# Per-parity completion semaphores for the output stores in the final layernorm stage of a raw Bass attention and mixture-of-experts layer

A Trainium2 kernel in raw Bass, reviewed for correctness before it was run.

## The reference

~~~python
import numpy as np
import jax
import jax.numpy as jnp
def _softmax(x, axis=-1):
    return jax.nn.softmax(x, axis=axis)
def _gelu(x):
    return jax.nn.gelu(x, approximate=True)
def _silu(x):
    return jax.nn.silu(x)
def _sigmoid(x):
    return jax.nn.sigmoid(x)
def _layernorm(x, axis=-1, eps=1e-05):
    m = jnp.mean(x, axis=axis, keepdims=True)
    v = jnp.var(x, axis=axis, keepdims=True)
    return (x - m) / jnp.sqrt(v + eps)
def _scatter_add(tgt, idx, src, axis=0):
    return tgt.at[idx].add(src)
def _segment_sum(src, seg, n):
    return jax.ops.segment_sum(src, seg, n)
kernel_name = 'mk_seq_postln_d1_jaxref_r8_1c47c1'
def setup_inputs(seed: int=0):
    np.random.seed(seed)
    _w = jnp.asarray
    def _L0_attn_setup():
        import jax, jax.numpy as jnp
        import numpy as np
        NUM_HEADS = 16
        WINDOW_SIZE = 32
        key = jax.random.key(seed)
        ks = jax.random.split(key, 5)
        B, S, H = (2, 256, 128)
        scale = 0.02
        return {'x': jax.random.normal(ks[0], (B, S, H), dtype=jnp.float32), 'Wq': jax.random.normal(ks[1], (H, H), dtype=jnp.float32) * scale, 'bq': jnp.zeros((H,), dtype=jnp.float32), 'Wk': jax.random.normal(ks[2], (H, H), dtype=jnp.float32) * scale, 'bk': jnp.zeros((H,), dtype=jnp.float32), 'Wv': jax.random.normal(ks[3], (H, H), dtype=jnp.float32) * scale, 'bv': jnp.zeros((H,), dtype=jnp.float32), 'Wo': jax.random.normal(ks[4], (H, H), dtype=jnp.float32) * scale, 'bo': jnp.zeros((H,), dtype=jnp.float32)}
    _L0_attn_in = _L0_attn_setup()
    def _L0_ffn_setup():
        import jax, jax.numpy as jnp
        import numpy as np
        D = 128
        H = 512
        E = 8
        TOPK = 2
        CAP_F = 1.25
        key = jax.random.key(seed)
        ks = jax.random.split(key, 6)
        sc = 0.02
        return {'x': jax.random.normal(ks[0], (4, 256, D), jnp.float32), 'Wg': jax.random.normal(ks[1], (D, E), jnp.float32) * sc, 'bg': jnp.zeros((E,), jnp.float32), 'W1': jax.random.normal(ks[2], (E, D, H), jnp.float32) * sc, 'W2': jax.random.normal(ks[3], (E, D, H), jnp.float32) * sc, 'W3': jax.random.normal(ks[4], (E, H, D), jnp.float32) * sc}
    _L0_ffn_in = _L0_ffn_setup()
    _d = {'L0_attn_x': _L0_attn_in['x'], 'L0_attn_Wq': _L0_attn_in['Wq'], 'L0_attn_bq': _L0_attn_in['bq'], 'L0_attn_Wk': _L0_attn_in['Wk'], 'L0_attn_bk': _L0_attn_in['bk'], 'L0_attn_Wv': _L0_attn_in['Wv'], 'L0_attn_bv': _L0_attn_in['bv'], 'L0_attn_Wo': _L0_attn_in['Wo'], 'L0_attn_bo': _L0_attn_in['bo'], 'L0_ffn_Wg': _L0_ffn_in['Wg'], 'L0_ffn_bg': _L0_ffn_in['bg'], 'L0_ffn_W1': _L0_ffn_in['W1'], 'L0_ffn_W2': _L0_ffn_in['W2'], 'L0_ffn_W3': _L0_ffn_in['W3']}
    _x0 = _d['L0_attn_x']
    _d['L0_attn_x'] = jax.random.normal(jax.random.fold_in(jax.random.key(seed), 1), (4, 512, 128), dtype=_x0.dtype)
    del _x0
    return _d
def reference(L0_attn_x, L0_attn_Wq, L0_attn_bq, L0_attn_Wk, L0_attn_bk, L0_attn_Wv, L0_attn_bv, L0_attn_Wo, L0_attn_bo, L0_ffn_Wg, L0_ffn_bg, L0_ffn_W1, L0_ffn_W2, L0_ffn_W3):
    def _L0_attn_ref(x, Wq, bq, Wk, bk, Wv, bv, Wo, bo):
        import jax, jax.numpy as jnp
        import numpy as np
        NUM_HEADS = 16
        WINDOW_SIZE = 32
        B, S, Hs = x.shape
        nh = NUM_HEADS
        hd = Hs // nh
        half_w = WINDOW_SIZE // 2
        q = (x @ Wq + bq).reshape(B, S, nh, hd)
        k = (x @ Wk + bk).reshape(B, S, nh, hd)
        v = (x @ Wv + bv).reshape(B, S, nh, hd)
        scores = jnp.einsum('bqhd,bkhd->bhqk', q, k) / jnp.sqrt(jnp.asarray(hd, x.dtype))
        idx = jnp.arange(S)
        band = jnp.abs(idx[:, None] - idx[None, :]) <= half_w
        scores = jnp.where(band[None, None, :, :], scores, -jnp.inf)
        attn = jax.nn.softmax(scores, axis=-1)
        out = jnp.einsum('bhqk,bkhd->bqhd', attn, v).reshape(B, S, Hs)
        return out @ Wo + bo
    def _L0_ffn_ref(x, Wg, bg, W1, W2, W3):
        import jax, jax.numpy as jnp
        import numpy as np
        D = 128
        H = 512
        E = 8
        TOPK = 2
        CAP_F = 1.25
        b, s, d = x.shape
        xt = x.reshape(-1, d)
        T = xt.shape[0]
        capacity = int(T / E * CAP_F)
        gate_logits = xt @ Wg + bg
        top_v, top_i = jax.lax.top_k(gate_logits, TOPK)
        expert_label = jax.nn.one_hot(top_i, E, dtype=xt.dtype).sum(axis=1)
        seq = jnp.cumsum(expert_label, axis=0) * expert_label
        valid = (seq > 0) & (seq <= capacity)
        slot = (seq - 1.0).astype(jnp.int32)
        flat_idx = jnp.where(valid, jnp.arange(E, dtype=jnp.int32)[None, :] * capacity + slot, E * capacity)
        src = jnp.broadcast_to(xt[:, None, :], (T, E, d)).reshape(-1, d)
        buf = jnp.zeros((E * capacity + 1, d), xt.dtype).at[flat_idx.reshape(-1)].set(src)
        disp = buf[:-1].reshape(E, capacity, d)
        h = jax.nn.silu(jnp.einsum('ecd,edh->ech', disp, W1)) * jnp.einsum('ecd,edh->ech', disp, W2)
        out = jnp.einsum('ech,ehd->ecd', h, W3)
        out_flat = jnp.concatenate([out.reshape(E * capacity, d), jnp.zeros((1, d), xt.dtype)], axis=0)
        all_expert_output = out_flat[flat_idx]
        sel = jnp.take_along_axis(all_expert_output, top_i[:, :, None], axis=1)
        routing_w = jax.nn.softmax(top_v, axis=-1)
        y = (routing_w[:, :, None] * sel).sum(axis=1)
        return y.reshape(b, s, d)
    x = L0_attn_x
    x = _layernorm(x + _L0_attn_ref(x, L0_attn_Wq, L0_attn_bq, L0_attn_Wk, L0_attn_bk, L0_attn_Wv, L0_attn_bv, L0_attn_Wo, L0_attn_bo), axis=-1)
    x = _layernorm(x + _L0_ffn_ref(x, L0_ffn_Wg, L0_ffn_bg, L0_ffn_W1, L0_ffn_W2, L0_ffn_W3), axis=-1)
    return x
_drawn_inputs = setup_inputs
def setup_inputs(seed=0):
    import zlib
    import numpy as np
    out = dict(_drawn_inputs(seed))
    spreads = {'L0_attn_bq': (0.0, 0.8),
     'L0_attn_bk': (0.0, 0.8),
     'L0_attn_bv': (0.0, 0.379),
     'L0_attn_bo': (0.0, 0.1),
     'L0_ffn_bg': (0.0, 0.8)}
    factors = {'L0_attn_Wq': 8.0,
     'L0_attn_Wk': 8.0,
     'L0_attn_Wv': 6.36,
     'L0_ffn_Wg': 8.0,
     'L0_ffn_W1': 8.0,
     'L0_ffn_W2': 8.0,
     'L0_ffn_W3': 8.0}
    for name, (base, spread) in spreads.items():
        noise = np.random.default_rng([zlib.crc32(name.encode()), seed]).standard_normal(out[name].shape)
        drawn = base * np.exp(spread * noise) if base else spread * noise
        out[name] = jnp.asarray(drawn.astype(out[name].dtype))
    for name, factor in factors.items():
        out[name] = (out[name] * factor).astype(out[name].dtype)
    return out
~~~

## The kernel before

This version failed with a semaphore race:

~~~text
SemaphoreRace: DVE (I-2579) waits for semaphore $173 stored >= 16, which can be met by Activation (I-1277) (incremented it to 16) and also by Activation (I-1279) (incremented it to 32): on hardware the wait may pass after either.
~~~

Parts that the change does not touch are left out, as marked.

~~~python
from contextlib import ExitStack
import numpy as np
import concourse.bass as bass
from concourse import mybir
ALU = mybir.AluOpType
ACT = mybir.ActivationFunctionType
AX = mybir.AxisListType.X
F32 = mybir.dt.float32
F32R = mybir.dt.float32r
FP16 = mybir.dt.float16
BF16 = mybir.dt.bfloat16
I32 = mybir.dt.int32
P = 128
B, S, D = 4, 512, 128
T = B * S
NT = T // P
NH, HD = 16, 8
HG, NG = 4, 4
HALF = 16
QB, KW = 32, 64
UB = 8
UT = UB * QB
NU = T // UT
PAIRS = [(0, 2), (1, 3), (4, 6), (5, 7)]
SP = S + 2 * HALF
NTERM = 3
KR = NTERM * HG * HD
OC = 2 * HG * HD + 2
E, H, CAP = 8, 512, 320
HC = H // P
ROW = D + 2
TR = S // P
ROUNDS = NU + 3
BIG = -1.0e30
SCALE = float(HD) ** -0.5
EPS = 1e-5
# ... lines 37 to 76 left out
def layer_kernel(nc, x, Wq, bq, Wk, bk, Wv, bv, Wo, bo, Wg, bg, W1, W2, W3,
                 c_ident, c_identb, c_mask, c_onehot, c_aux, c_tri, c_merge, c_vx, c_small, c_disp, out):
    x_d = x.rearrange("b (t p) d -> b p t d", p=P)
    out_d = out.rearrange("b (t p) d -> b p t d", p=P)
    disp = nc.dram_tensor("dispatched", [E * CAP + 2 * T, ROW], F32).ap()
    back = nc.dram_tensor("returned", [2 * T + E * CAP, D], F32).ap()
# ... lines 83 to 93 left out
    with ExitStack() as ctx:
        def sem(name):
            return ctx.enter_context(nc.semaphore(name))
        def sb(name, shape, dt, c=ctx):
            return c.enter_context(nc.sbuf_tensor(name, shape, dt))
        def ps(name, dt=F32):
            return ctx.enter_context(nc.psum_tensor(name, [P, 512], dt))
# ... lines 101 to 151 left out
        lg = sb("lg", [P, TR, E], F32, actx)
        tmp = sb("tmp", [P, TR, E], F32, actx)
        pick = sb("pick", [P, 2, TR, E], F32, actx)
        top = sb("top", [P, 2, TR], F32, actx)
        pos = sb("pos", [P, 2, TR], F32, actx)
        label = sb("label", [P, TR, E], BF16, actx)
        seq = sb("seq", [P, TR, E], F32, actx)
        base = sb("base", [P, E], F32, actx)
        slot = sb("slot", [P, 2, TR], F32, actx)
        flat = sb("flat", [P, 2, TR], F32, actx)
        valid = sb("valid", [P, 2, TR], F32, actx)
        gap = sb("gap", [P, TR], F32, actx)
        egap = sb("egap", [P, TR], F32, actx)
        wgt = sb("wgt", [P, 2, TR], F32, actx)
        index = sb("index", [P, 2, TR], I32, actx)
        zero = sb("zero", [P, 1024], F32, actx)
        actx.close()
        ectx = ExitStack()
        xe = sb("xe", [P, 3, 3, ROW], F32, ectx)
        xeT_hi = sb("xeT_hi", [P, 2, CAP], F32R, ectx)
        xeT_lo = sb("xeT_lo", [P, 2, CAP], F32R, ectx)
        gate = sb("gate", [P, 2, CAP], F32, ectx)
        h32 = sb("h32", [P, 2, CAP], F32, ectx)
        h_hi = sb("h_hi", [P, 4, CAP], F32R, ectx)
        h_lo = sb("h_lo", [P, 4, CAP], F32R, ectx)
        yT = sb("yT", [P, 2, CAP], F32, ectx)
        ye = sb("ye", [P, 2, 3, D], F32, ectx)
        ret = sb("ret", [P, 3, 3], I32, ectx)
        y01 = sb("y01", [P, 2, 2, TR, D], F32, ectx)
        z = sb("z", [P, 2, TR, D], F32, ectx)
        zo = sb("zo", [P, 2, TR, D], F32, ectx)
        ectx.close()
        s_bank = [ps("s_bank0"), ps("s_bank1")]
        t_bank = [ps("t_bank0"), ps("t_bank1")]
        o_bank = [ps("o_bank0"), ps("o_bank1")]
        m_bank = [ps("m_bank0"), ps("m_bank1")]
        def mb(use):
            return m_bank[spare[use] % 2]
        def count(*use):
            return spare[use] + 1
        x_in = [sem(f"x_in{b}") for b in range(B)]
        wp_in, consts_in, tables_in, wg_in, mT_rows_in = map(sem, ("wp_in", "consts_in", "tables_in", "wg_in", "mT_rows_in"))
        zeroed, dram_set = sem("zeroed"), sem("dram_set")
        wp_split_hi, wp_split = sem("wp_split_hi"), sem("wp_split")
        spare_filled, spare_free = sem("spare_filled"), sem("spare_free")
        xT_hi_done = sem("xT_hi_done")
        qk_hi_done = sem("qk_hi_done")
        q3_in, k3_in = sem("q3_in"), sem("k3_in")
        qx_done = sem("qx_done")
        vx_hi_done = sem("vx_hi_done")
        s_filled, s_maxed = sem("s_filled"), sem("s_maxed")
        nmax_hi, nmax_split = sem("nmax_hi"), sem("nmax_split")
        t_filled, p32_done, p_hi_done, p_lo_done = map(sem, ("t_filled", "p32_done", "p_hi_done", "p_lo_done"))
        o_filled, o32_done, o_hi_done, o_lo_done = map(sem, ("o_filled", "o32_done", "o_hi_done", "o_lo_done"))
        at_hi_done = sem("at_hi_done")
        bo_added = sem("bo_added")
        var_done, rstd_done, x2_done, x2b_done = map(sem, ("var_done", "rstd_done", "x2_done", "x2b_done"))
        gap_done, egap_done, label_done = map(sem, ("gap_done", "egap_done", "label_done"))
        rows_done, sent = sem("rows_done"), [sem(f"sent{i}") for i in range(2)]
        w_in = [sem(f"w_in{i}") for i in range(3)]
        w_hi_done, w_split = sem("w_hi_done"), sem("w_split")
        xe_in = [sem(f"xe_in{i}") for i in range(3)]
        xeT_filled, xeT_hi_done, xeT_split = map(sem, ("xeT_filled", "xeT_hi_done", "xeT_split"))
        ab_filled, gate_done, h_done, h_hi_done, h_split = map(sem, ("ab_filled", "gate_done", "h_done", "h_hi_done", "h_split"))
        w3_done, yT_done, yb_filled, ye_done, ret_done = map(sem, ("w3_done", "yT_done", "yb_filled", "ye_done", "ret_done"))
        returned = [sem("returned_even"), sem("returned_odd")]
        y_in = [sem("y_in0"), sem("y_in1")]
        fin_var, fin_rstd, fin_done = sem("fin_var"), sem("fin_rstd"), sem("fin_done")
        stored = sem("stored")
        chain = sem("vector_chain")
        block = ctx.enter_context(nc.Block())
        @block.sync
        def _(sp):
            sp.dma_start(x_sb[:, 0:TR, :], x_d[0]).then_inc(x_in[0], 16)
            for i, w in enumerate((Wq, Wk, Wv, Wo)):
                sp.dma_start(p32[:, 0, i * D:(i + 1) * D], w).then_inc(wp_in, 16)
            for t, src in ((ident[:], c_ident), (small[:], c_small), (identb[:], c_identb),
                           (vx_hi[:, 0].rearrange("p a c -> p (a c)"), c_vx),
                           (vx_hi[:, 1].rearrange("p a c -> p (a c)"), c_vx),
                           (mask[:], c_mask), (onehot[:], c_onehot),
                           (merge[:], c_merge), (tri[:], c_tri),
                           (bias[:, 0:1], bq.rearrange("(a b) -> a b", b=1)),
                           (bias[:, 1:2], bk.rearrange("(a b) -> a b", b=1)),
                           (bias[:, 2:3], bv.rearrange("(a b) -> a b", b=1))):
                sp.dma_start(t, src).then_inc(consts_in, 16)
            for i in range(2):
                sp.dma_start(mT[64:96, i, :], c_onehot).then_inc(mT_rows_in, 16)
            sp.dma_start(aux[:].rearrange("p a b c d -> p (a b c d)"), c_aux).then_inc(tables_in, 16)
            sp.dma_start(wg[:], Wg).then_inc(tables_in, 16)
            sp.dma_start(bo_row[:], bo.partition_broadcast(P)).then_inc(tables_in, 16)
            sp.dma_start(bg_row[:], bg.partition_broadcast(P)).then_inc(tables_in, 16)
            for b in range(1, B):
                sp.dma_start(x_sb[:, b * TR:(b + 1) * TR, :], x_d[b]).then_inc(x_in[b], 16)
            def w_load(n):
                e, part = divmod(n, 3)
                if n >= 3:
                    sp.wait_ge(w_split, n - 2)
                dst, src = w_raw[:, n % 3, :], (W1, W2, W3)[part][e]
                if part == 2:
                    dst, src = dst.rearrange("p (c d) -> p c d", c=HC), src.rearrange("(c p) d -> p c d", p=P)
                sp.dma_start(dst, src).then_inc(w_in[part], 16)
            for u in range(NU):
                if u % 2 == 0:
                    b = u // 2
                    for i, dst in enumerate((q3, k3)):
                        sp.wait_ge(spare_free, count("qk"[i], b))
                        if i == 0 and b >= 1:
                            sp.wait_ge(qx_done, HG * 2 * b)
                        if i == 1 and b >= 2:
                            sp.wait_ge(s_filled, 8 * (b - 1))
                            sp.wait_ge(t_filled, 8 * (b - 1))
                        for g in range(NG):
                            rows = slice(32 * g, 32 * g + 32)
                            for term in range(NTERM):
                                part = qk_lo if term == 1 + i else qk_hi
                                to = (q3[32 * term:32 * term + 32, g, :] if i == 0 else
                                      k3[32 * term:32 * term + 32, b % 2, g, HALF:HALF + S])
                                sp.dma_start(to, part[rows, i, :]).then_inc((q3_in, k3_in)[i], 16)
                if u == 0:
                    sp.dma_start(disp[0:E * CAP, :], c_disp).then_inc(dram_set, 16)
                    sp.wait_ge(zeroed, 1)
                    for i in range(2 * T * D // (P * 1024)):
                        rows = 1024 * P // D
                        sp.dma_start(back[i * rows:(i + 1) * rows, :].rearrange("(p r) d -> p (r d)", p=P),
                                     zero[:]).then_inc(dram_set, 16)
                for i in range(3):
                    w_load(3 * u + i)
            for e in range(E):
                if e == 0:
                    for i in range(2):
                        sp.wait_ge(sent[i], 16 * TR * 2 * 2)
                if e >= 3:
                    sp.wait_ge(ye_done, 3 * (e - 2))
                    sp.wait_ge(ret_done, 2 * (e - 2))
                rows = disp[e * CAP:(e + 1) * CAP, :]
                sp.dma_start(xe[:, e % 3, 0:2, :], rows[0:256, :].rearrange("(j p) d -> p j d", p=P)).then_inc(xe_in[e % 3], 16)
                sp.dma_start(xe[0:64, e % 3, 2, :], rows[256:CAP, :]).then_inc(xe_in[e % 3], 16)
            for i in range(2):
                sp.wait_ge(returned[i], 48 * E // 2)
            for b in range(B):
                if b >= 2:
                    sp.wait_ge(fin_done, TR * (b - 1))
                for i in range(2):
                    src = back[i * T + b * S:i * T + (b + 1) * S, :].rearrange("(t p) d -> p t d", p=P)
                    sp.dma_start(y01[:, b % 2, i], src).then_inc(y_in[b % 2], 16)
            sp.wait_ge(stored, 16 * B)
        @block.gpsimd
        def _(gp):
            gp.memset(zero[:], 0.0).then_inc(zeroed, 1)
            gp.memset(mhalf[:], -0.5).then_inc(zeroed, 1)
            gp.memset(ones[:], 1.0).then_inc(zeroed, 1)
            gp.memset(base[:], 0.0).then_inc(zeroed, 1)
            for t in (xT_hi, xT_lo):
                for i in range(2):
                    gp.memset(t[:, i, 0:HALF], 0.0).then_inc(zeroed, 1)
                    gp.memset(t[:, i, HALF + S:SP], 0.0).then_inc(zeroed, 1)
            for i in range(2):
                gp.memset(k3[:, i, :, 0:HALF], 0.0).then_inc(zeroed, 1)
                gp.memset(k3[:, i, :, HALF + S:SP], 0.0).then_inc(zeroed, 1)
            gp.memset(vx_lo[:], 0.0).then_inc(zeroed, 1)
            def w_split_third(n):
                e, part = divmod(n, 3)
                gp.wait_ge(w_in[part], 16 * (e + 1))
                cols = slice(part * H, (part + 1) * H)
                gp.tensor_copy(w_hi[:, e, cols], w_raw[:, n % 3, :]).then_inc(w_hi_done, 1)
                gp.wait_ge(w_hi_done, n + 1)
                gp.tensor_tensor(w_lo[:, e, cols], w_raw[:, n % 3, :], w_hi[:, e, cols].bitcast(F32),
                                 ALU.subtract).then_inc(w_split, 1)
            def o_low(n):
                j = n % 4
                gp.wait_ge(o_hi_done, n + 1)
                gp.tensor_tensor(o_lo[:, j].rearrange("p s (g c) -> p s g c", g=NG),
                                 o32[:, n % 2, :].rearrange("p (g s c) -> p s g c", g=NG, s=2),
                                 o_hi[:, j].rearrange("p s (g c) -> p s g c", g=NG),
                                 ALU.subtract).then_inc(o_lo_done, 1)
            for u in range(ROUNDS):
                if u < NU:
                    if u == 0:
                        gp.wait_ge(consts_in, 16 * 12)
                    gp.wait_ge(q3_in, 16 * 12 * (u // 2 + 1))
                    if u >= 2:
                        gp.wait_ge(t_filled, 4 * (u - 1))
                    src = q3[:, :, (u % 2) * UT:(u % 2 + 1) * UT].rearrange("p g (b q) -> p g b q", b=UB)
                    for h in range(HG):
                        gp.tensor_scalar(qx[:, u % 2, :, :, h * QB:(h + 1) * QB], src, small[0:KR, 4 + h:5 + h],
                                         1.0, ALU.mult, ALU.mult).then_inc(qx_done, 1)
                if u == 0:
                    gp.wait_ge(tables_in, 16 * 4)
                if u < NU and u % 2 == 0:
                    b = u // 2
                    gp.wait_ge(spare_filled, count("xT", b))
                    xb = x_sb[:, b * TR:(b + 1) * TR, :]
                    gp.tensor_tensor(xb, xb, bo_row[:].unsqueeze(1).to_broadcast([P, TR, D]), ALU.add).then_inc(bo_added, 1)
                for j in range(4):
                    if 1 <= u <= NU and j < 3:
                        w_split_third(3 * (u - 1) + j)
                    if 1 <= u <= NU and j >= 1:
                        o_low(4 * (u - 1) + j - 1)
                    for what, i in after_step(u, j):
                        if what == "WO":
                            gp.wait_ge(var_done, i + 1)
                            gp.tensor_tensor(rstd[:, 0:2], vareps[:, 0:2], mhalf[:, 0:2], ALU.pow).then_inc(rstd_done, 1)
                        if what == "RK":
                            if i == 0:
                                gp.wait_ge(dram_set, 16 * 5)
                            gp.wait_ge(rows_done, i + 1)
                            for t in range(TR):
                                for k in range(2):
                                    rows = x2a[:, i * TR + t, :] if k == 0 else x2b[:, t, :]
                                    gp.indirect_dma_start(
                                        disp, bass.IndirectOffsetOnAxis(ap=index[:, k, t:t + 1], axis=0),
                                        rows, None).then_inc(sent[i % 2], 16)
                if 1 <= u <= NU:
                    o_low(4 * (u - 1) + 3)
# ... lines 366 to 377 left out
        def _(act):
# ... lines 379 to 390 left out
                    if u % 2 == 0:
                        b = u // 2
                        act.wait_ge(spare_filled, count("xT", b))
                        act.activation(xT_hi[:, b % 2, HALF:HALF + S], mb(("xT", b))[:, :], ACT.Copy).then_inc(xT_hi_done, 1)
                        for i, what in enumerate("qk"):
                            act.wait_ge(spare_filled, count(what, b))
                            if b >= 1:
                                act.wait_ge((q3_in, k3_in)[i], 16 * 12 * b)
                            act.activation(qk_hi[:, i, :], mb((what, b))[:, :], ACT.Identity,
                                           bias=bias[:, i:i + 1]).then_inc(qk_hi_done, 1)
                    act.wait_ge(spare_filled, count("V", u))
                    v = mb(("V", u))[:, :].rearrange("p (a c) -> p a c", c=32)
                    act.activation(vx_hi[0:64, u % 2, :, 0:32], v[0:64], ACT.Copy).then_inc(vx_hi_done, 1)
                    act.activation(vx_hi[64:128, u % 2, :, 32:64], v[64:128], ACT.Copy).then_inc(vx_hi_done, 1)
                for j in range(4):
                    if 1 <= u <= NU:
                        n = 4 * (u - 1) + j
                        act.wait_ge(t_filled, n + 1)
                        if n >= 2:
                            act.wait_ge(p_lo_done, n - 1)
                            act.wait_ge(o_filled, n - 1)
                        if n == 0:
                            act.wait_ge(wp_split, 1)
                        act.activation(p32[:, n % 2, :], t_bank[n % 2][:, :], ACT.Exp, scale=SCALE).then_inc(p32_done, 1)
                        act.activation(p_hi[:, n % 2, :], t_bank[n % 2][:, :], ACT.Exp, scale=SCALE).then_inc(p_hi_done, 1)
                        if j >= 1:
                            o_high(n - 1)
                    for what, i in after_step(u, j):
                        if what == "AT":
                            act.wait_ge(spare_filled, count(what, i))
                            act.activation(at_hi[:], mb((what, i))[:, 0:UT], ACT.Identity, bias=bias[:, 2:3]).then_inc(at_hi_done, 1)
                        if what == "copy":
                            act.wait_ge(x2_done, 4 * i + 4)
                            if i >= 1:
                                act.wait_ge(sent[(i - 1) % 2], 16 * TR * 2 * ((i - 1) // 2 + 1))
                            act.activation(x2b[:, :, 0:D], x2a[:, i * TR:(i + 1) * TR, 0:D], ACT.Copy).then_inc(x2b_done, 1)
                        if what == "LG":
                            act.wait_ge(gap_done, i + 1)
                            act.activation(egap[:], gap[:], ACT.Exp).then_inc(egap_done, 1)
                if 1 <= u <= NU:
                    o_high(4 * (u - 1) + 3)
            def expert_in(e):
                act.wait_ge(xeT_filled, e + 1)
                act.activation(xeT_hi[:, e % 2, :], m_bank[0][:, 0:CAP], ACT.Copy).then_inc(xeT_hi_done, 1)
            def expert_out(e):
                act.wait_ge(w3_done, HC * (e + 1))
                if e >= 2:
                    act.wait_ge(yb_filled, e - 1)
                act.activation(yT[:, e % 2, :], o_bank[e % 2][:, 0:CAP], ACT.Copy).then_inc(yT_done, 1)
            expert_in(0)
            for m in range(HC * E + 4):
                if m < HC * E:
                    act.wait_ge(ab_filled, m + 1)
                    if m >= 2:
                        act.wait_ge(h_done, m - 1)
                    act.activation(gate[:, m % 2, :], s_bank[m % 2][:, 0:CAP], ACT.Silu).then_inc(gate_done, 1)
                if 1 <= m <= HC * E:
                    k = m - 1
                    act.wait_ge(h_done, k + 1)
                    if k >= 4:
                        act.wait_ge(w3_done, k - 3)
                    act.activation(h_hi[:, k % 4, :], h32[:, k % 2, :], ACT.Copy).then_inc(h_hi_done, 1)
                if m % HC == 3 and m // HC + 1 < E:
                    expert_in(m // HC + 1)
                if m % HC == 2 and m >= HC:
                    expert_out(m // HC - 1)
            for b in range(B):
                act.wait_ge(fin_done, TR * (b + 1))
                act.dma_start(out_d[b], zo[:, b % 2]).then_inc(stored, 16)
        @block.vector
        def _(ve):
            steps = [0]
            def link(ins):
                steps[0] += 1
                ins.then_inc(chain, 1)
                ve.wait_ge(chain, steps[0])
            ve.wait_ge(wp_split_hi, 1)
            ve.tensor_tensor(wp_lo[:].rearrange("p a b -> p (a b)"), p32[:, 0, :],
                             wp_hi[:].rearrange("p a b -> p (a b)"), ALU.subtract).then_inc(wp_split, 1)
            ve.wait_ge(consts_in, 16 * 12)
            ve.wait_ge(zeroed, 17)
            def low_p(n):
                ve.wait_ge(p_hi_done, n + 1)
                if n >= 2:
                    ve.wait_ge(o_filled, n - 1)
                ve.tensor_tensor(p_lo[:, n % 2, :], p32[:, n % 2, :], p_hi[:, n % 2, :],
                                 ALU.subtract).then_inc(p_lo_done, 1)
            def normalise(n):
                ve.wait_ge(o_filled, n + 1)
                o = o_bank[n % 2][:, 0:NG * OC].rearrange("p (g c) -> p g c", g=NG)
                link(ve.reciprocal(rden[:], o[:, :, 64:66]))
                link(ve.tensor_tensor(rmask[:], rden[:].unsqueeze(3).to_broadcast([P, NG, 2, HG]),
                                      small[:, 0:4].unsqueeze(1).unsqueeze(1).to_broadcast([P, NG, 2, HG]), ALU.mult))
                if n >= 2:
                    ve.wait_ge(o_lo_done, n - 1)
                ve.tensor_tensor(o32[:, n % 2, :].rearrange("p (g a c) -> p g a c", g=NG, a=8),
                                 o[:, :, 0:64].rearrange("p g (a c) -> p g a c", a=8),
                                 rmask[:].rearrange("p g s h -> p g (s h)").unsqueeze(3).to_broadcast([P, NG, 8, HD]),
                                 ALU.mult).then_inc(o32_done, 1)
            def route(b):
                ve.wait_ge(spare_filled, count("LG", b))
                ve.tensor_tensor(lg[:], mb(("LG", b))[:, 0:TR * E].rearrange("p (t e) -> p t e", e=E),
                                 bg_row[:].unsqueeze(1).to_broadcast([P, TR, E]), ALU.add).then_inc(spare_free, 1)
                ve.wait_ge(spare_free, count("LG", b))
                rev = small[:, 8:16].unsqueeze(1).to_broadcast([P, TR, E])
                for k in range(2):
                    link(ve.tensor_reduce(top[:, k, :], lg[:], AX, ALU.max))
                    link(ve.tensor_tensor(tmp[:], lg[:], top[:, k, :].unsqueeze(2).to_broadcast([P, TR, E]), ALU.is_equal))
                    link(ve.tensor_tensor(tmp[:], tmp[:], rev, ALU.mult))
                    link(ve.tensor_reduce(pos[:, k, :], tmp[:], AX, ALU.max))
                    link(ve.tensor_tensor(pick[:, k], pos[:, k, :].unsqueeze(2).to_broadcast([P, TR, E]), rev, ALU.is_equal))
                    if k == 0:
                        link(ve.scalar_tensor_tensor(out=lg[:], in0=pick[:, 0], scalar=-3.0e38, in1=lg[:],
                                                     op0=ALU.mult, op1=ALU.add))
                ve.tensor_tensor(label[:], pick[:, 0], pick[:, 1], ALU.add).then_inc(label_done, 1)
                ve.tensor_tensor(gap[:], top[:, 1, :], top[:, 0, :], ALU.subtract).then_inc(gap_done, 1)
            def place(b):
                ve.wait_ge(spare_filled, count("RK", b))
                m = mb(("RK", b))
                link(ve.tensor_tensor(seq[:], m[:, 0:TR * E].rearrange("p (t e) -> p t e", e=E),
                                      base[:].unsqueeze(1).to_broadcast([P, TR, E]), ALU.add))
                ve.tensor_tensor(base[:], m[:, TR * E:TR * E + E], base[:], ALU.add).then_inc(spare_free, 1)
                for k in range(2):
                    link(ve.tensor_tensor(tmp[:], seq[:], pick[:, k], ALU.mult))
                    link(ve.tensor_reduce(slot[:, k, :], tmp[:], AX, ALU.add))
                link(ve.tensor_scalar(flat[:], pos[:], -float(CAP), float(E * CAP - 1), ALU.mult, ALU.add))
                link(ve.tensor_tensor(flat[:], flat[:], slot[:], ALU.add))
                link(ve.tensor_scalar(valid[:], slot[:], float(CAP), None, ALU.is_le))
                tok = small[:, 16 + b * TR:16 + (b + 1) * TR]
                for k in range(2):
                    link(ve.tensor_scalar(slot[:, k, :], tok, float(E * CAP + k * T), None, ALU.add))
                link(ve.tensor_tensor(flat[:], flat[:], slot[:], ALU.subtract))
                link(ve.tensor_tensor(flat[:], flat[:], valid[:], ALU.mult))
                if b >= 1:
                    ve.wait_ge(sent[(b - 1) % 2], 16 * TR * 2 * ((b - 1) // 2 + 1))
                link(ve.tensor_tensor(index[:], flat[:], slot[:], ALU.add))
                ve.wait_ge(egap_done, b + 1)
# ... lines 528 to 580 left out
                            ve.tensor_copy(x2T[:], mb((what, i))[:, :]).then_inc(spare_free, 1)
                        if what == "LG":
                            route(i)
                        if what == "RK":
                            place(i)
                        if what == "norm":
                            ve.wait_ge(rstd_done, i + 1)
                            for t in range(2):
                                ve.tensor_scalar(x2a[:, 2 * i + t, 0:D], res[:, t, :], mv[:, t, 0:1], rstd[:, t:t + 1],
                                                 ALU.subtract, ALU.mult).then_inc(x2_done, 1)
                            ve.wait_ge(x2_done, 2 * i + 2)
                if u < NU:
                    ve.wait_ge(s_maxed, 4 * u + 4)
                    ve.tensor_copy(nmax2[:, 0, :], nmax[:, u % 2, :]).then_inc(nmax_hi, 1)
                    ve.wait_ge(nmax_hi, u + 1)
                    ve.tensor_tensor(nmax2[:, 1, :], nmax[:, u % 2, :], nmax2[:, 0, :], ALU.subtract).then_inc(nmax_split, 1)
                if 1 <= u <= NU:
                    normalise(4 * (u - 1) + 3)
                if u < NU:
                    ve.wait_ge(spare_filled, count("mT", u))
                    ve.tensor_copy(mT[0:64, u % 2, :], mb(("mT", u))[0:64, 0:64].bitcast(BF16)).then_inc(spare_free, 1)
            def expert_in(e):
                ve.wait_ge(xeT_hi_done, e + 1)
                ve.tensor_tensor(xeT_lo[:, e % 2, :], m_bank[0][:, 0:CAP], xeT_hi[:, e % 2, :].bitcast(F32),
                                 ALU.subtract).then_inc(xeT_split, 1)
                if e >= 3:
                    ve.wait_ge(returned[(e - 3) % 2], 48 * ((e - 3) // 2 + 1))
                ve.wait_ge(xe_in[e % 3], 32 * (e // 3 + 1))
                ve.tensor_copy(ret[:, e % 3, 0:2], xe[:, e % 3, 0:2, D + 1]).then_inc(ret_done, 1)
                ve.tensor_copy(ret[0:64, e % 3, 2:3], xe[0:64, e % 3, 2, D + 1:D + 2]).then_inc(ret_done, 1)
            def expert_back(e):
                ve.wait_ge(yb_filled, e + 1)
                if e >= 2:
                    ve.wait_ge(returned[e % 2], 48 * (e // 2))
                for j in range(3):
                    n = P if j < 2 else 64
                    ve.tensor_scalar(ye[0:n, e % 2, j, :], m_bank[1][0:n, j * D:(j + 1) * D], xe[0:n, e % 3, j, D:D + 1],
                                     None, ALU.mult).then_inc(ye_done, 1)
            expert_in(0)
            for m in range(HC * E + 5):
                if m < HC * E:
                    ve.wait_ge(gate_done, m + 1)
                    if m >= 2:
                        ve.wait_ge(h_hi_done, m - 1)
                        ve.wait_ge(h_split, m - 1)
                    ve.tensor_tensor(h32[:, m % 2, :], gate[:, m % 2, :], t_bank[m % 2][:, 0:CAP], ALU.mult).then_inc(h_done, 1)
                if 1 <= m <= HC * E:
                    k = m - 1
                    ve.wait_ge(h_hi_done, k + 1)
                    if k >= 4:
                        ve.wait_ge(w3_done, k - 3)
                    ve.tensor_tensor(h_lo[:, k % 4, :], h32[:, k % 2, :], h_hi[:, k % 4, :].bitcast(F32),
                                     ALU.subtract).then_inc(h_split, 1)
                if m % HC == 3 and m // HC + 1 < E:
                    expert_in(m // HC + 1)
                if m % HC == 0 and m >= 2 * HC:
                    expert_back(m // HC - 2)
            for b in range(B):
                ve.wait_ge(y_in[b % 2], 32 * (b // 2 + 1))
                link(ve.tensor_tensor(z[:, b % 2], y01[:, b % 2, 0], y01[:, b % 2, 1], ALU.add))
                link(ve.tensor_tensor(z[:, b % 2], z[:, b % 2], x2a[:, b * TR:(b + 1) * TR, 0:D], ALU.add))
                for t in range(TR):
                    link(ve.bn_stats(stats[:, t, :], z[:, b % 2, t, :]))
                for t in range(TR):
                    link(ve.bn_aggr(mv[:, t, :], stats[:, t, :]))
                ve.tensor_scalar(vareps[:], mv[:, :, 1], EPS, None, ALU.add).then_inc(fin_var, 1)
                ve.wait_ge(fin_rstd, b + 1)
                if b >= 2:
                    ve.wait_ge(stored, 16 * (b - 1))
                for t in range(TR):
                    ve.tensor_scalar(zo[:, b % 2, t, :], z[:, b % 2, t, :], mv[:, t, 0:1], rstd[:, t:t + 1],
                                     ALU.subtract, ALU.mult).then_inc(fin_done, 1)
        @block.tensor
        def _(pe):
            def spare_bank(use):
                if spare[use] >= 2:
                    pe.wait_ge(spare_free, spare[use] - 1)
                return mb(use)
            def scores_q(n):
                u, j = divmod(n, 4)
                if n >= 2:
                    pe.wait_ge(s_maxed, n - 1)
                if j == 0:
                    pe.wait_ge(qx_done, HG * (u + 1))
                    pe.wait_ge(k3_in, 16 * 12 * (u // 2 + 1))
                bank, b, blk = s_bank[n % 2], u // 2, (u % 2) * UB + 2 * j
                pe.matmul(bank[:, :].rearrange("p (s g k) -> p s g k", s=2, g=NG), onehot[:],
                          mask[:, blk:blk + 2, :].unsqueeze(2).to_broadcast([QB, 2, NG, KW]),
                          start=True, stop=False, skip_group_check=True)
                for s in range(2):
                    for g in range(NG):
                        c = (s * NG + g) * KW
                        mm = pe.matmul(bank[:, c:c + KW], qx[:, u % 2, g, 2 * j + s, :],
                                       k3[:, b % 2, g, QB * (blk + s):QB * (blk + s) + KW],
                                       start=False, stop=True, skip_group_check=True)
                mm.then_inc(s_filled, 1)
            def scores_k(n):
                u, j = divmod(n, 4)
                b, half = divmod(u, 2)
                if j == 0:
                    pe.wait_ge(spare_free, count("mT", u))
                if n >= 2:
                    pe.wait_ge(p_hi_done, n - 1)
                bank = t_bank[n % 2]
                for g in range(NG):
                    pe.matmul(bank[:, g * P:(g + 1) * P], aux[:, half, j, g, :], mT[:, u % 2, :],
                              start=(g == 0), stop=False, skip_group_check=True)
                for s, blk in enumerate(PAIRS[j]):
                    key = QB * (half * UB + blk)
                    for g in range(NG):
                        mm = pe.matmul(bank[KW * s:KW * s + KW, g * P:(g + 1) * P],
                                       k3[:, b % 2, g, key:key + KW], qx[:, u % 2, g, blk, :],
                                       start=False, stop=True, skip_group_check=True)
                mm.then_inc(t_filled, 1)
            def output(n):
                u, j = divmod(n, 4)
                pe.wait_ge(p_lo_done, n + 1)
                if j == 0:
                    pe.wait_ge(spare_free, count("V", u))
                if n >= 2:
                    pe.wait_ge(o32_done, n - 1)
                for g in range(NG):
                    o = o_bank[n % 2][:, g * OC:(g + 1) * OC]
                    hi, lo = p_hi[:, n % 2, g * P:(g + 1) * P], p_lo[:, n % 2, g * P:(g + 1) * P]
                    pe.matmul(o, hi, vx_hi[:, u % 2, j * NG + g, :], start=True, stop=False)
                    pe.matmul(o, hi, vx_lo[:, u % 2, j * NG + g, :], start=False, stop=False)
                    mm = pe.matmul(o, lo, vx_hi[:, u % 2, j * NG + g, :], start=False, stop=True)
                mm.then_inc(o_filled, 1)
            pe.wait_ge(consts_in, 16 * 12)
            pe.wait_ge(zeroed, 17)
            for u in range(ROUNDS):
                if u < NU:
                    b = u // 2
                    if u % 2 == 0:
                        m = spare_bank(("xT", b))
                        pe.wait_ge(x_in[b], 16)
                        for t in range(TR):
# ... lines 718 to 843 left out
PSUM_USES = ("AT", "WO", "XT2", "LG", "RK")
# ... lines 845 to 863 left out
_INS = ["L0_attn_x", "L0_attn_Wq", "L0_attn_bq", "L0_attn_Wk", "L0_attn_bk", "L0_attn_Wv", "L0_attn_bv",
        "L0_attn_Wo", "L0_attn_bo", "L0_ffn_Wg", "L0_ffn_bg", "L0_ffn_W1", "L0_ffn_W2", "L0_ffn_W3"]
def kernel(**inputs):
# ... lines 867 to 871 left out
    args = [nc.dram_tensor(name, a.shape, mybir.dt.from_np(a.dtype), kind="ExternalInput").ap()
            for name, a in arrays.items()]
    out = nc.dram_tensor("out", [B, S, D], F32, kind="ExternalOutput").ap()
# ... lines 875 to 878 left out
~~~

## The change

The last stage normalises four batches into the double-buffered tile `zo`, and the Activation queue stores each batch to `out`. The change replaces the single `stored` counter with `stored_even` and `stored_odd`, so each half of `zo` has its own completion count. The Vector engine then waits only for the store that last read the half it is about to overwrite. The sync engine closes the kernel by waiting for both counters to reach their totals.

~~~diff
--- before.py
+++ after.py
@@ -216,9 +216,9 @@
         w3_done, yT_done, yb_filled, ye_done, ret_done = map(sem, ("w3_done", "yT_done", "yb_filled", "ye_done", "ret_done"))
         returned = [sem("returned_even"), sem("returned_odd")]
         y_in = [sem("y_in0"), sem("y_in1")]
         fin_var, fin_rstd, fin_done = sem("fin_var"), sem("fin_rstd"), sem("fin_done")
-        stored = sem("stored")
+        stored = [sem("stored_even"), sem("stored_odd")]
         chain = sem("vector_chain")
         block = ctx.enter_context(nc.Block())
         @block.sync
         def _(sp):
@@ -293,9 +293,10 @@
                     sp.wait_ge(fin_done, TR * (b - 1))
                 for i in range(2):
                     src = back[i * T + b * S:i * T + (b + 1) * S, :].rearrange("(t p) d -> p t d", p=P)
                     sp.dma_start(y01[:, b % 2, i], src).then_inc(y_in[b % 2], 16)
-            sp.wait_ge(stored, 16 * B)
+            for i in range(2):
+                sp.wait_ge(stored[i], 16 * B // 2)
         @block.gpsimd
         def _(gp):
             gp.memset(zero[:], 0.0).then_inc(zeroed, 1)
             gp.memset(mhalf[:], -0.5).then_inc(zeroed, 1)
@@ -455,9 +456,9 @@
                 if m % HC == 2 and m >= HC:
                     expert_out(m // HC - 1)
             for b in range(B):
                 act.wait_ge(fin_done, TR * (b + 1))
-                act.dma_start(out_d[b], zo[:, b % 2]).then_inc(stored, 16)
+                act.dma_start(out_d[b], zo[:, b % 2]).then_inc(stored[b % 2], 16)
         @block.vector
         def _(ve):
             steps = [0]
             def link(ins):
@@ -645,9 +646,9 @@
                     link(ve.bn_aggr(mv[:, t, :], stats[:, t, :]))
                 ve.tensor_scalar(vareps[:], mv[:, :, 1], EPS, None, ALU.add).then_inc(fin_var, 1)
                 ve.wait_ge(fin_rstd, b + 1)
                 if b >= 2:
-                    ve.wait_ge(stored, 16 * (b - 1))
+                    ve.wait_ge(stored[b % 2], 16 * (b // 2))
                 for t in range(TR):
                     ve.tensor_scalar(zo[:, b % 2, t, :], z[:, b % 2, t, :], mv[:, t, 0:1], rstd[:, t:t + 1],
                                      ALU.subtract, ALU.mult).then_inc(fin_done, 1)
         @block.tensor
~~~

## The check

The check is the build for the chip, then a run in the instruction-level simulator with its race detector on. The run must end, and the outputs must be finite and agree with the reference within bounds. The ways it can end:

A. it passes
B. a data race: two accesses to the same memory (SBUF, PSUM or DRAM) that nothing orders, a PSUM bank conflict among them
C. a semaphore race: a wait that different increments can meet, or an increment or clear that is not ordered with a wait and can change what the wait sees
D. deadlock or hang: instructions wait on each other for ever, whether the build finds the cycle, the simulator stops, or the run times out
E. NaN or inf turns up in an output or on the way
F. wrong values: finite, but they differ from the reference by more than the check allows
G. a read of memory that was never written or still holds another tile's data, or an access out of bounds
H. the build refuses the kernel: no space, an operand or instruction that the hardware rules do not allow, or a check of the builder such as low-precision accumulation
I. the chip stops the program with an error

## The review, before the run

**The changed semaphore.** With `B = 4`, `act.dma_start(out_d[b], zo[:, b % 2]).then_inc(stored[b % 2], 16)` gives `stored[0]` its increments from b=0 and b=2, and `stored[1]` from b=1 and b=3.

- The Vector wait `ve.wait_ge(stored[b % 2], 16 * (b // 2))` asks for 16 at b=2 on `stored[0]`, and for 16 at b=3 on `stored[1]`. Each value matches the first store of that parity.
- The second store on a counter cannot meet that wait early. Store b=2 sits behind `act.wait_ge(fin_done, TR * (b + 1))`, that is 12. Counts 9 to 12 of `fin_done` come from Vector instructions after the wait at b=2. Store b=3 is held the same way by 16.
- The old fault came from stores 0 and 1 sharing one counter with nothing ordering their completions. They now count separately.
- The sync engine's closing wait is `16 * B // 2` = 32 on each counter, which is the exact total. The two stores of one counter are ordered through Vector and `fin_done`, so only the second can reach 32.

No use of `stored` as a bare semaphore remains in the lines shown. The semaphore list grows from about 75 to 76. With `stored` numbered 173, the list ends near 175, well inside the 256 the Trainium skill's overview page gives.

**Buffers of the final stage.**
- `zo[:, b % 2]`: written by Vector, read by the store, reuse guarded by the wait above. Safe.
- `y01[:, b % 2]`: the load for b≥2 waits `fin_done >= TR * (b - 1)`, 4 then 8. This is after Vector finished with that half. Safe.
- `y_in[b % 2]`: two loads make 32 per batch and the wait is `32 * (b // 2 + 1)`. Loads for b+2 start after Vector has passed the wait for b. Safe.
- `z`, `mv`, `stats`: Vector only, with `link` on the dependent steps.
- `rstd`: Pool rewrites it after `fin_var`, which Vector raises after the previous batch's `zo` instructions. The Pool lines are not shown.
- Stores to `out_d[b]` are disjoint, and the closing waits cover all four.

**Other DMA counters of the same kind.**
- `sent[i % 2]`: 8 scatters give 128 per round, and the waits use `16 * TR * 2`. `place` and the `copy` step wait for the previous round. Safe.
- `returned[e % 2]`: 48 per expert. `expert_back(e)` waits for e−2 before producing data for e, and `expert_in(3)` at m=11 precedes `expert_back(2)` at m=16. Safe.
- `xe_in[e % 3]`: reloads wait `ye_done` and `ret_done` of expert e−3. Safe.
- `w_in[part]`: reloads wait `w_split` at n−2, after the previous load was consumed. Safe.
- `q3_in`, `k3_in`: waits are on full groups of 192. The next group needs later PE and Pool work. Safe.
- `dram_set`: one fill plus four zero writes is 80, equal to `16 * 5`. `zeroed` reaches 17.

**Deadlock.** At b=2 Vector waits for store 0, which needs only `fin_done >= 4`, already reached. There is no cycle. The earlier run also got to this point, since both b=0 and b=1 stores appear in its message.

**Routing and numerics.** `flat` resolves to `CAP*e + slot - 1`, invalid picks go to `E*CAP + k*T + tok`, and every value is an exact integer in fp32. Unreturned rows of `back` are zero-filled, which matches dropped tokens. Projections and experts use hi/lo splits. A near-tie in the gate or a wrong constant table could still give wrong values.

**Least trusted place.** The changed lines close by count. The earlier failure stopped the run before any comparison that can be seen here, so the values as a whole, the hidden constant tables and the hidden Pool lines deserve the least trust. A further race reported only at the end of a run is the next risk.

A 0.77, B 0.05, C 0.05, D 0.01, E 0.01, F 0.08, G 0.01, H 0.01, I 0.01

Forecast: A

## The result

The version passed the check.

## Why

The earlier run decides where the risk was. It failed on "waits for semaphore $173 stored >= 16", which two Activation increments could meet. The old wait was `16 * (b - 1)`, and this is 16 only at b=2, the first trip with `b >= 2`. The counter rose to 16 with one store and to 32 with another, which are the stores for b=0 and b=1. Store 1 needs only `fin_done` at 8, and Vector reaches 8 before it gets to the b=2 wait. Both stores could therefore be in flight at that wait.

A DMA's 16 increments come from up to 16 engines that finish separately. The Trainium skill's page "DMA: Bandwidth & Descriptors" says that two DMAs in flight on one semaphore can fill a count before the earlier one has landed. Vector could then have overwritten `zo[:, 0]` while store 0 was still reading it.

**The new wait.** `then_inc(stored[b % 2], 16)` gives the even counter stores 0 and 2, and the odd counter stores 1 and 3. `ve.wait_ge(stored[b % 2], 16 * (b // 2))` asks for 16 at b=2 and for 16 at b=3.
- Store 2 sits behind `act.wait_ge(fin_done, TR * (b + 1))`, which is 12. Increments 9 to 12 are issued by Vector after its b=2 wait.
- Store 3 needs 16, and increments 13 to 16 come after the b=3 wait.

Each wait can thus be met only by the first store of its parity.

**The closing wait.** `16 * B // 2` is 32 on each counter, which is the total of two stores. The second store cannot start before Vector has seen the first at 16, so reaching 32 means that both are complete.

**Neighbouring counters.**
- `y_in[b % 2]` takes 32 per batch. The load for b=2 waits for `fin_done` at 4, after Vector has passed its b=0 wait.
- `returned` takes 48 per expert. `expert_in(3)`, called at m=11, waits for 48 on the even counter. Expert 2's rows are scaled in `expert_back(2)` at m=16, so they cannot contribute to that wait, provided that the left-out return of those rows waits for the scaling.
- `xe_in` and `w_in` reload only after `ye_done`, `ret_done` or `w_split` shows that the old contents were used.

**Slips that would break it (not run).** Suppose the old value `16 * (b - 1)` had stayed on the split counters. In code order at b=3, Vector's wait comes before its `zo` instructions, and Activation's `fin_done` wait for 16 comes before store 3. Vector would wait for 32 on the odd counter. Store 1 gives 16 of that, and the rest must come from store 3, which waits for `fin_done` increments that Vector has not reached. That is a deadlock. A closing wait left at `16 * B`, which is 64, on either counter would never be met, since each ends at 32.

**What stays open.** The pass gives no error margin, so how close the values lie to the bound is unknown. The pass covers the lines that are left out, such as Pool's `fin_rstd` work, but their ordering cannot be traced here.

## On a chip

No chip run is shown. The split counters rest on program order and on full completion counts, and the Trainium skill's DMA page says the full count is what shows that data has landed, so that part does not depend on simulated timing. The values are less settled: the ScalarE page measures hardware `exp` up to 165 ULP off, and nothing shown says how close this kernel's results or its top-two gate choices come to the limits.

## The review in hindsight

The forecast was right. The deciding step was the one under the changed semaphore: "Counts 9 to 12 of `fin_done` come from Vector instructions after the wait at b=2." It shows that the second store on a counter cannot start before the wait on the first has passed, which is exactly what failed between stores 0 and 1 in the old version. Splitting a counter by parity is not enough without that step.

The review then put the same question to `returned`, `xe_in`, `w_in`, `sent`, `q3_in` and `y_in`. That was the right use of the time, because the earlier run's message names a single wait and a second fault of the same kind could have stood behind it. Its remaining doubt about values and left-out lines was fair.

One line is thin: the entry on `rstd` names `fin_var` but stops at the left-out Pool lines, so it closes nothing by itself. No real error was found.

## What to carry to other kernels

When a double-buffered tile is drained by DMA, give each slot its own completion semaphore, and check that the next DMA on that semaphore is held behind the wait for the last one. After the split, recount every wait: the per-trip value becomes the number of earlier uses of that slot times the increments of one use (16 for each DMA in it), and the closing wait becomes the per-slot total. Then put the same question to every other DMA counter in the kernel, because a race report names one wait and says nothing about the rest.
